# A change to a kernel

A Trainium2 kernel in raw Bass. Each change is traced through the code before it is run; then its result is given, and at the end why.

## The inputs

The reference program's inputs, by name, type and shape:

~~~text
x: float32 [32, 128, 128]
ctx_1024: float32 [32, 77, 128]
L0_attn_Wq: float32 [128, 128]
L0_attn_bq: float32 [128]
L0_attn_Wk: float32 [128, 128]
L0_attn_bk: float32 [128]
L0_attn_Wv: float32 [128, 128]
L0_attn_bv: float32 [128]
L0_attn_gamma: float32 [128]
L0_attn_beta: float32 [128]
L0_xattn_Wq: float32 [128, 128]
L0_xattn_bq: float32 [128]
L0_xattn_Wk: float32 [128, 128]
L0_xattn_bk: float32 [128]
L0_xattn_Wv: float32 [128, 128]
L0_xattn_bv: float32 [128]
L0_xattn_Wo: float32 [128, 128]
L0_xattn_bo: float32 [128]
L0_ffn_router_w: float32 [128, 16]
L0_ffn_router_b: float32 [16]
L0_ffn_w1: float32 [16, 128, 256]
L0_ffn_b1: float32 [16, 256]
L0_ffn_w2: float32 [16, 256, 128]
L0_ffn_b2: float32 [16, 128]
~~~

## The kernel

This version passes the check below. Parts that the changes do not touch are left out, as marked.

~~~python
from contextlib import ExitStack
import numpy as np
import concourse.bass as bass
from concourse import mybir
ALU = mybir.AluOpType
ACT = mybir.ActivationFunctionType
AX = mybir.AxisListType
F32 = mybir.dt.float32
F16 = mybir.dt.float16
P = 128
B = 4
SEQS = 32
GROUPS = SEQS // B
T = B * P
CTX = 77
HEADS = 16
HD = 8
BLK = 4
E = 16
# ... lines 20 to 26 stand in the diff
MAX_SCALE = 64.0
SETS = 4
MAX_ROWS = (3, 7)
SPREAD = 16 * (2 * 3 * BLK + 2)
FAR = -3.0e38
THETA = 10000.0
def constants():
    half = np.arange(0, P, 2, dtype=np.float32)
    inv = (np.float32(1.0) / np.float32(THETA) ** (half / np.float32(P))).astype(np.float32)
    ang = (np.arange(P, dtype=np.float32)[:, None] * inv).astype(np.float32)
    cos, sin = np.cos(ang).astype(np.float32), np.sin(ang).astype(np.float32)
    cos2, sin2 = np.repeat(cos, 2, axis=1), np.repeat(sin, 2, axis=1)
    ident = np.eye(P, dtype=np.float32)
    sin_t = sin2.T.copy()
# ... lines 41 to 43 left out
    head_of = (ch[:, None] // HD == np.arange(HEADS)[None, :]).astype(np.float32)
    max_rows = np.zeros((P, 1), np.float32)
    for row in MAX_ROWS:
        max_rows[row::32] = -MAX_SCALE
    cols = dict(ident=ident, cos=cos2, sin_neg=-sin, sin=sin, cos_t=cos2.T, sin_t=sin_t,
                same_head=same_head, head_of=head_of,
                max_rows=max_rows)
    at, where = 0, {}
    for k, v in cols.items():
        where[k] = (at, v.shape[1])
        at += v.shape[1]
    return np.ascontiguousarray(np.concatenate(list(cols.values()), axis=1), np.float32), where
PE_AT = dict(x_t=0, q=2, kv01=7, kv23=7, k_mean=16, kv=21, den=27, out=32, cx_t=44, v1=46, x1_t=48,
             k=50, q_x=50, scores=(10, 12, 13, 16), max_t=20, scores_t=(24, 30, 36, 40), values=(36,
# ... lines 58 to 70 stand in the diff
ACT_EARLY = dict(x_t=0, q=3, kv23=6, cx_t=44, x1_t=51, k=51, q_x=58, max_t=23, scores_t=(27, 30, 32,
                 42), ao_t=48, x2_t=63)
DVE_EARLY = dict(q=5, kv01=5, kv23=6, k_rot=8, k_mean=10, kv=19, den=25, out=31, norm1=34, norm2=36,
                 x1=42, v1=44, v_high=53, k=49, q_x=53, scores=(9, 12, 13, 14), max=20, parts=(28,
# ... lines 75 to 83 stand in the diff
    with ctx:
        def sb(name, shape, dt=F32):
            return ctx.enter_context(nc.sbuf_tensor(name, shape, dt))
        def sem(name):
            return ctx.enter_context(nc.semaphore(name))
        cst = sb("cst", [P, consts.shape[1]])
        def c_(name):
            a, n = where[name]
            return cst[:, a:a + n]
        ident = c_("ident")
        ident16 = sb("ident16", [P, P], F16)
        mean_col = sb("mean_col", [P, 1])
        half_pow = sb("half_pow", [P, B])
        w_in = sb("w_in", [P, 3, P])
        wq_t = sb("wq_t", [P, P])
        wkv_t = sb("wkv_t", [P, 2, P])
        xw = sb("xw", [P, 4, P])
        wide = sb("wide", [P, 6, P])
        rb = sb("rb", [P, E])
        bq = sb("bq", [P, 1])
        xbq = sb("xbq", [P, 1])
        xbk = sb("xbk", [P, 1])
        rw = sb("rw", [P, E])
        rwh = sb("rwh", [P, E], F16)
        rwl = sb("rwl", [P, E], F16)
        b1_in = sb("b1_in", [E * HALF, P])
        b1 = sb("b1", [P, E, HALF])
        b2 = sb("b2", [E, P])
        w_stage = sb("w_stage", [P, E * HID])
# ... lines 113 to 120 stand in the diff
        cx_t = sb("cx_t", [P, B * CTX])
        qg = sb("qg", [P, T])
        q = sb("q", [P, T])
        q_cos = sb("q_cos", [P, T])
        q_swap = sb("q_swap", [P, T])
        q_sin = sb("q_sin", [P, T])
        qr = sb("qr", [P, T])
        kb = sb("kb", [P, B, P])
        v = sb("v", [P, B, P])
        kg = sb("kg", [P, B, P])
        k_cos = sb("k_cos", [P, B, P])
        k_sin = sb("k_sin", [P, B, P])
        kr = sb("kr", [P, B, P])
        k_mean = sb("k_mean", [P, B, HEADS])
# ... lines 135 to 144 left out
        x1_t = sb("x1_t", [P, T])
        v1 = sb("v1", [CTX, B, HEADS, HD])
        v_hl = sb("v_hl", [CTX, B, HEADS, 2, HD + 1], F16)
        kx = sb("kx", [P, 2, B * CTX], F16)
        qx = sb("qx", [P, 2, T], F16)
        k_rep = sb("k_rep", [P, BLK, B * CTX], F16)
        q_rep = sb("q_rep", [P, BLK, T], F16)
        zero_rows = sb("zero_rows", [4, BLK, T], F16)
        mx = sb("mx", [P, B, HEADS])
        mx_hl = sb("mx_hl", [P, B, 2, HEADS], F16)
        mx_t = sb("mx_t", [2 * HEADS, B * P], F16)
        prob_h = sb("prob_h", [CTX, 2, HEADS * P], F16)
        prob_l = sb("prob_l", [CTX, 2, HEADS * P], F16)
# ... lines 158 to 160 left out
        ao_t = sb("ao_t", [P, T])
# ... lines 162 to 164 left out
        mv = sb("mv", [P, 4, B, 2])
        ve = sb("ve", [P, 4, B])
        rstd = sb("rstd", [P, 4, B])
        x2h = sb("x2h", [P, T], F16)
        x2l = sb("x2l", [P, T], F16)
        x2 = sb("x2", [P, B, P])
        lg = sb("lg", [P, B, E + 8])
        top = sb("top", [P, B, 8])
        cut = sb("cut", [P, B, E + 8])
        chosen = sb("chosen", [P, B, E])
        lgm = sb("lgm", [P, B, E])
        th = sb("th", [P, B, E])
        num = sb("num", [P, B, E])
        dnm = sb("dnm", [P, B, E])
# ... lines 179 to 196 stand in the diff
        bH = ps[:, 6:8, :]
        names = """ld_id ld_c ld_b1 ld_wide ld_xwide ld_xw ld_b ld_in ld_w1 ld_w2 ld_x ld_cx ld_swap ld_rep ld_mx st_out
            i_ones i_idb i_rows i_wt i_wtc i_b1t i_b2 i_wh i_ws i_wl i_rw i_rwl i_v1 i_lg
            x_tp x_tc q_p qg q q_cos q_sin qr kv01_p kv23_p kb v kg k_cos k_sin kr
            k_mean_p k_mean kv_p kv d_p den z out_p oz res x_beta
            st1 ag1 ve1 rs1 resg y1 st2 ag2 ve2 rs2 x1
# ... lines 203 to 219 stand in the diff
            return min(n, GROUPS) if isinstance(n, int) else n
        x_dram = A["x"].rearrange("(g b) n c -> g n b c", b=B)
        cx_dram = A["ctx_1024"].rearrange("(g b) n c -> g n b c", b=B)
        out_dram = out.rearrange("(g b) n c -> g n b c", b=B)
        def row(name):
            return A[name].rearrange("(a n) -> a n", a=1)
        block = ctx.enter_context(nc.Block())
        @block.sync
        def _(sp):
            def load_x(a):
                since(sp, "res", a)
                since(sp, "x_beta", a)
                sp.dma_start(x[:, :, :], x_dram[a]).then_inc(s["ld_x"], 16)
            def load_cx(a):
                since(sp, "cx_tp", a)
                sp.dma_start(cx[:, :, :], cx_dram[a]).then_inc(s["ld_cx"], 16)
            def swap(a):
                since(sp, "q", a + 1)
                since(sp, "q_sin", a)
                sp.dma_start(q_swap[0::2, :], q[1::2, :]).then_inc(s["ld_swap"], 16)
                sp.dma_start(q_swap[1::2, :], q[0::2, :]).then_inc(s["ld_swap"], 16)
            def spread(a):
                since(sp, "t_p", B * a)
                sp.wait_ge(s["i_rows"], 6)
                for to, parts, low_set, high, low in ((k_rep, kx, 1, "kxh", "kxl"), (q_rep, qx, 2, "qxh", "qxl")):
                    for n in (0, 3 - low_set, low_set):
                        since(sp, low if n == low_set else high, a + 1)
# ... lines 247 to 254 left out
            def store(f):
                since(sp, "fin", f + 1)
                sp.dma_start(out_dram[f], fin[:, :, :]).then_inc(s["st_out"], 16)
# ... lines 258 to 289 left out
        def _(pool):
# ... lines 291 to 296 left out
            pool.dma_start(b2[:, :], A["L0_ffn_b2"]).then_inc(s["i_b2"], 16)
# ... lines 298 to 304 left out
            pool.memset(lg[:, :, E:E + 8], FAR).then_inc(s["i_lg"], 1)
# ... lines 306 to 310 left out
            def linear(a, p):
                if p == at["x_beta"]:
# ... lines 313 to 315 left out
                    pool.tensor_tensor(x_beta[:, :, :], x[:, :, :], wide[:, 3:4, :].broadcast_to([P, B, P]), ALU.add).then_inc(s["x_beta"], 1)
                if p == at["k_rot"]:
# ... lines 318 to 320 left out
                    pool.tensor_tensor(kr[:, :, :], k_cos[:, :, :], k_sin[:, :, :], ALU.add).then_inc(s["kr"], 1)
                if p == at["q_rot"]:
                    since(pool, "q_cos", a + 1)
                    since(pool, "q_sin", a + 1)
                    since(pool, "out_p", a)
                    pool.tensor_tensor(qr[:, :], q_cos[:, :], q_sin[:, :], ALU.add).then_inc(s["qr"], 1)
                if p == at["res"]:
                    since(pool, "oz", a + 1)
                    pool.tensor_tensor(res[:, :, :], oz[:, :, :], x[:, :, :], ALU.add).then_inc(s["res"], 1)
# ... lines 330 to 333 left out
            def entry(a, p):
                if p == at["v_low"]:
                    since(pool, "vh", a + 1)
                    pool.tensor_tensor(v_hl[:, :, :, 1, 0:HD], v1[:, :, :, :], v_hl[:, :, :, 0, 0:HD], ALU.subtract).then_inc(s["vl"], 1)
            def cross(g, p):
                if p == at["x1"]:
                    since(pool, "x1", g + 1)
                    pool.wait_ge(s["ld_xwide"], 16 * 3)
                    since(pool, "y2", g)
                    pool.tensor_tensor(x1_bo[:, :, :], x1[:, :, :], wide[:, 5:6, :].broadcast_to([P, B, P]), ALU.add).then_inc(s["x1_bo"], 1)
                for b in range(B):
                    if p == at["parts"][b]:
                        n = B * g + b
                        since(pool, "prob_h", n + 1)
                        since(pool, "av_p", n - 1)
                        c = slice(0, POOL_COLS)
                        pool.tensor_tensor(prob_l[:, b % 2, c], prob[:, b % 2, c], prob_h[:, b % 2, c], ALU.subtract).then_inc(s["low_pool"], 1)
                if p == at["x2"]:
                    power(2, g, "ve3", "rs3")
# ... lines 353 to 372 stand in the diff
                            linear(a, p)
# ... lines 374 to 381 stand in the diff
            with pool.Fori(1, GROUPS - 2) as f:
                body(f, f + 1, f + 2)
            body(GROUPS - 2, GROUPS - 1, None)
            body(GROUPS - 1, None, None)
            power(3, GROUPS - 1, "ve4", "rs4")
        @block.scalar
        def _(act):
            at = ACT_EARLY
            act.dma_start(ident, consts[:, 0:P]).then_inc(s["ld_id"], 16)
            for i, n in enumerate(("L0_attn_Wq", "L0_attn_Wk", "L0_attn_Wv")):
# ... lines 392 to 400 stand in the diff
            act.copy(wkv_t[:, :, :], bA[:, P:3 * P].rearrange("p (i n) -> p i n", i=2)).then_inc(s["i_wtc"], 1)
# ... lines 402 to 412 stand in the diff
                        act.activation(k_rep[:, i, :], cst[:, 0:B * CTX], ACT.Identity, bias=c_("max_rows"), scale=0.0).then_inc(s["i_rows"], 1)
                    act.wait_ge(s["i_rw"], 16)
                    act.activation(rwh[:, :], rw[:, :], ACT.Copy, scale=WS).then_inc(s["i_rwl"], 1)
            def linear(a, p):
                if p == at["x_t"]:
                    since(act, "x_tp", a + 1)
                    act.copy(x_t[:, :], bE).then_inc(s["x_tc"], 1)
                if p == at["q"]:
                    since(act, "q_p", a + 1)
                    act.wait_ge(s["ld_b"], 16 * 3)
                    since(act, "q", a)
                    act.activation(qg[:, :], bE, ACT.Gelu, bias=bq[:, :]).then_inc(s["qg"], 1)
                if p == at["kv23"]:
                    since(act, "kb", 2 * (a + 1))
# ... lines 427 to 429 left out
                    act.activation(kg[:, :, :], kb[:, :, :], ACT.Gelu).then_inc(s["kg"], 1)
            def entry(a, p):
                if p == at["cx_t"]:
                    since(act, "cx_tp", a + 1)
                    act.copy(cx_t[:, :], bC[:, 0:B * CTX]).then_inc(s["cx_tc"], 1)
                if p == at["x1_t"]:
                    since(act, "x1_tp", a + 1)
                    act.copy(x1_t[:, :], bC).then_inc(s["x1_tc"], 1)
                if p == at["k"]:
                    since(act, "k_p", a + 1)
                    since(act, "ld_rep", SPREAD * a)
                    act.activation(kx[:, 0, :], bD[:, 0:B * CTX], ACT.Identity, bias=xbk[:, :]).then_inc(s["kxh"], 1)
                if p == at["q_x"]:
                    since(act, "q_xp", a + 1)
                    act.activation(qx[:, 0, :], bC, ACT.Identity, bias=xbq[:, :]).then_inc(s["qxh"], 1)
            def cross(g, p):
                if p == at["max_t"]:
                    since(act, "mxt_p", g + 1)
                    since(act, "ld_mx", 2 * 16 * g)
                    act.copy(mx_t[:, :], bA[0:2 * HEADS, 0:B * P // 2].bitcast(F16)).then_inc(s["mxt_c"], 1)
                for b in range(B):
                    n = B * g + b
                    if p == at["scores_t"][b]:
# ... lines 453 to 455 left out
                        act.wait_ge(s["i_wl"], 4)
                        act.activation(prob[:, b % 2, :].rearrange("p (r n) -> p r n", r=4), ps[0:CTX, 0:4, :],
                                       ACT.Exp, scale=float(HD) ** -0.5).then_inc(s["prob"], 1)
                if p == at["ao_t"]:
                    since(act, "ao_tp", g + 1)
                    act.copy(ao_t[:, :], bA).then_inc(s["ao_tc"], 1)
                if p == at["x2_t"]:
                    since(act, "x2_tp", g + 1)
                    since(act, "h_p", HALF * E * g)
                    since(act, "lg_p", g)
                    act.copy(x2h[:, :], bA).then_inc(s["x2h"], 1)
            def router(f, p):
                if p == at["weights"]:
                    since(act, "lgm", f + 1)
                    act.activation(th[:, :, :], lgm[:, :, :], ACT.Tanh, scale=0.5).then_inc(s["th"], 1)
                if p == at["c_t"]:
                    since(act, "cw_tp", f + 1)
                    act.copy(cw_t[:, :], ps[0:E, 4, :]).then_inc(s["cw_tc"], 1)
            def gelu(f, e):
                n = E * f + e
# ... lines 476 to 487 stand in the diff
                for e in range(E):
# ... lines 489 to 496 stand in the diff
                            linear(a, p)
# ... lines 498 to 505 stand in the diff
            body(None, 0, 1)
            body(0, 1, 2)
            with act.Fori(1, GROUPS - 2) as f:
                body(f, f + 1, f + 2)
            body(GROUPS - 2, GROUPS - 1, None)
            body(GROUPS - 1, None, None)
        @block.tensor
        def _(pe):
            at = PE_EARLY
            pe.wait_ge(s["ld_id"], 16)
            pe.wait_ge(s["ld_in"], 16 * 3)
            for i in range(3):
                m = pe.transpose(bA[:, i * P:(i + 1) * P], w_in[:, i, :], ident)
            m.then_inc(s["i_wt"], 1)
            def linear(a, p):
                if p == at["x_t"]:
# ... lines 522 to 524 left out
                    since(pe, "acc_b2", a - 2)
                    for b in range(B):
                        m = pe.transpose(bE[:, b * P:(b + 1) * P], x[:, b, :], ident)
                    m.then_inc(s["x_tp"], 1)
                if p == at["q"]:
                    pe.wait_ge(s["i_wtc"], 2)
                    since(pe, "x_tc", a + 1)
                    pe.matmul(bE, wq_t[:, :], x_t[:, :], start=True, stop=True).then_inc(s["q_p"], 1)
                for j in range(2):
                    if p == at[("kv01", "kv23")[j]]:
# ... lines 535 to 538 left out
                        for b in range(2):
                            m = pe.matmul(bE[:, b * 2 * P:(b + 1) * 2 * P], x_t[:, (2 * j + b) * P:(2 * j + b + 1) * P],
                                          wkv_t[:, :, :], start=True, stop=True)
                        m.then_inc(s[("kv01_p", "kv23_p")[j]], 1)
                if p == at["k_mean"]:
# ... lines 544 to 546 left out
                    for b in range(B):
                        m = pe.matmul(bE[:, b:b + 1], kg[:, b, :], mean_col[:, :], start=True, stop=True)
                    m.then_inc(s["k_mean_p"], 1)
                if p == at["kv"]:
                    since(pe, "kr", a + 1)
                    since(pe, "k_mean", a + 1)
                    for b in range(B):
                        m = pe.matmul(bE[:, b * P:(b + 1) * P], kr[:, b, :], v[:, b, :], start=True, stop=True)
                    m.then_inc(s["kv_p"], 1)
                if p == at["den"]:
                    since(pe, "kv", a + 1)
                    for b in range(B):
                        m = pe.matmul(bE[:, b * HEADS:(b + 1) * HEADS], q[:, b * P:(b + 1) * P], k_mean[:, b, :], start=True, stop=True)
                    m.then_inc(s["d_p"], 1)
                if p == at["out"]:
                    since(pe, "den", a + 1)
                    since(pe, "qr", a + 1)
                    for b in range(B):
                        m = pe.matmul(bE[:, b * P:(b + 1) * P], qr[:, b * P:(b + 1) * P], kv[:, b, :], start=True, stop=True)
# ... lines 566 to 591 left out
            def cross(g, p):
                if p == at["max_t"]:
                    since(pe, "mxl", g + 1)
                    pe.wait_ge(s["i_idb"], 1)
                    for b in range(B):
                        m = pe.transpose(bA[0:2 * HEADS, b * P // 2:(b + 1) * P // 2].bitcast(F16), mx_hl[:, b, :, :], ident16[:, :])
                    m.then_inc(s["mxt_p"], 1)
                for b in range(B):
                    if p == at["values"][b]:
                        values(g, b)
# ... lines 602 to 605 left out
                if p == at["ao_t"]:
# ... lines 607 to 610 left out
                if p == at["wo"]:
                    since(pe, "ao_tc", g + 1)
                    for b in range(B):
                        m = pe.matmul(bB[:, b * P:(b + 1) * P], ao_t[:, b * P:(b + 1) * P], xw[:, 3, :], start=True, stop=True)
                    m.then_inc(s["wo_p"], 1)
                if p == at["x2_t"]:
# ... lines 617 to 620 left out
            def scores(g, b):
                for half in range(2):
                    if b == 0:
                        since(pe, "lg", g)
# ... lines 625 to 643 left out
            def values(g, b):
# ... lines 645 to 653 left out
                for r in range(4):
                    for i in range(BLK):
                        c, to = (4 * r + i) * P, 2 * W * (4 * i + r)
                        pe.matmul(bE[:, to:to + 2 * W], prob_h[:, b % 2, c:c + P], v_hl[:, b, 4 * i + r, :, :], start=True, stop=False)
                        m = pe.matmul(bE[:, to:to + W], prob_l[:, b % 2, c:c + P], v_hl[:, b, 4 * i + r, 0, :], start=False, stop=True)
                m.then_inc(s["av_p"], 1)
            def router(f, p):
                if p == at["logits"]:
# ... lines 662 to 670 left out
                    m.then_inc(s["lg_p"], 1)
                if p == at["c_t"]:
                    since(pe, "cw", f + 1)
                    since(pe, "av", B * min_groups(f + 2))
                    for b in range(B):
                        m = pe.transpose(ps[0:E, 4, b * P:(b + 1) * P], cw[:, b, :], ident)
                    m.then_inc(s["cw_tp"], 1)
                if p == at["b2"]:
                    since(pe, "cw_tc", f + 1)
                    pe.wait_ge(s["i_b2"], 16)
                    for b in range(B):
                        m = pe.matmul(bE[:, b * P:(b + 1) * P], cw_t[:, b * P:(b + 1) * P], b2[:, :], start=True, stop=True)
                    m.then_inc(s["b2_p"], 1)
            def first(f, e):
                n = E * f + e
                if e == 0:
                    since(pe, "x2l", f + 1)
                for h in range(HALF):
                    since(pe, "gelu", HALF * (n - 1) + h + 1)
                    wh, wl = w1h[:, e, h * P:(h + 1) * P], w1l[:, e, h * P:(h + 1) * P]
                    pe.matmul(bH[:, h, :], wh, x2h[:, :], start=True, stop=False)
                    pe.matmul(bH[:, h, :], wh, x2l[:, :], start=False, stop=False)
# ... lines 693 to 707 stand in the diff
                at = PE_EARLY if f is None else PE_AT
                for e in range(E):
                    for p in range(PLACES * e, PLACES * (e + 1)):
                        if f is not None and e > 0 and p % PLACES == at["next"]:
                            first(f, e)
                        if a is not None:
                            linear(a, p)
                            entry(a, p)
                        if g is not None:
                            cross(g, p)
                        if f is not None and p % PLACES == at["second"]:
                            if e >= LAG:
                                second(f, e - LAG)
                            elif not first_group(f):
                                second(f - 1, E - LAG + e)
                        if f is not None:
                            if p == at["first"]:
                                first(f, 0)
                            router(f, p)
            body(None, None, 0)
            pe.wait_ge(s["ld_b1"], 16)
# ... lines 729 to 735 stand in the diff
            body(GROUPS - 2, GROUPS - 1, None)
            body(GROUPS - 1, None, None)
            for e in range(E - LAG, E):
                second(GROUPS - 1, e)
        @block.vector
        def _(dve):
            at = DVE_EARLY
            def low_router():
                dve.wait_ge(s["i_rwl"], 1)
                dve.scalar_tensor_tensor(out=rwl[:, :], in0=rw[:, :], scalar=WS, in1=rwh[:, :], op0=ALU.mult, op1=ALU.subtract).then_inc(s["i_rwl"], 1)
            def static_wait():
                dve.wait_ge(s["ld_c"], 16)
            def wide_b(ap, n=B):
                return ap.rearrange("p (a n) -> p a n", a=1).broadcast_to([P, n, ap.shape[1]])
            def by_seq(ap):
                return ap[:, :].rearrange("p (b n) -> p b n", b=B)
            def moments(k, src, g, used, st, ag, vn, eps):
# ... lines 753 to 762 left out
                dve.tensor_scalar(ve[:, k, :], mv[:, k, :, 1], eps, None, ALU.add).then_inc(s[vn], 1)
            def linear(a, p):
                if p == at["q"]:
# ... lines 766 to 769 left out
                    dve.tensor_scalar(q[:, :], qg[:, :], 0.21, None, ALU.add).then_inc(s["q"], 1)
                    since(dve, "q", a + 1)
                    since(dve, "qr", a)
                    dve.tensor_tensor(by_seq(q_cos), by_seq(q), wide_b(c_("cos_t")), ALU.mult).then_inc(s["q_cos"], 1)
                for j in range(2):
                    if p == at[("kv01", "kv23")[j]]:
# ... lines 776 to 780 left out
                        both = bE.rearrange("p (b i n) -> p b i n", b=2, i=2)
                        dve.tensor_tensor(kb[:, 2 * j:2 * j + 2, :], both[:, :, 0, :], wide_b(wide[:, 0, :], 2), ALU.add).then_inc(s["kb"], 1)
                        dve.tensor_tensor(v[:, 2 * j:2 * j + 2, :], both[:, :, 1, :], wide_b(wide[:, 1, :], 2), ALU.add).then_inc(s["v"], 1)
                if p == at["k_rot"]:
                    since(dve, "kg", a + 1)
                    since(dve, "kr", a)
                    dve.scalar_tensor_tensor(out=k_cos[:, :, :], in0=kg[:, :, :], scalar=0.21, in1=wide_b(c_("cos")), op0=ALU.add, op1=ALU.mult).then_inc(s["k_cos"], 1)
                    for to, name in ((0, "sin_neg"), (1, "sin")):
                        dve.scalar_tensor_tensor(out=k_sin[:, :, to::2], in0=kg[:, :, 1 - to::2], scalar=0.21, in1=wide_b(c_(name)),
                                                 op0=ALU.add, op1=ALU.mult).then_inc(s["k_sin"], 1)
                if p == at["q_sin"]:
                    since(dve, "ld_swap", 2 * 16 * (a + 1))
                    since(dve, "qr", a)
                    dve.tensor_tensor(by_seq(q_sin), by_seq(q_swap), wide_b(c_("sin_t")), ALU.mult).then_inc(s["q_sin"], 1)
                if p == at["k_mean"]:
                    since(dve, "k_mean_p", a + 1)
                    since(dve, "d_p", a)
                    dve.scalar_tensor_tensor(out=k_mean[:, :, :], in0=bE[:, 0:B].rearrange("p (b a) -> p b a", a=1).broadcast_to([P, B, HEADS]),
                                             scalar=0.21, in1=wide_b(c_("head_of")), op0=ALU.add, op1=ALU.mult).then_inc(s["k_mean"], 1)
                if p == at["kv"]:
                    since(dve, "kv_p", a + 1)
                    since(dve, "out_p", a)
                    dve.tensor_tensor(kv[:, :, :], by_seq(bE), wide_b(c_("same_head")), ALU.mult).then_inc(s["kv"], 1)
                if p == at["den"]:
                    since(dve, "d_p", a + 1)
                    dve.tensor_scalar(den[:, :], bE[:, 0:B * HEADS], 1e-6, None, ALU.add).then_inc(s["den"], 1)
                    since(dve, "den", a + 1)
                    since(dve, "oz", a)
                    dve.reciprocal(z[:, :], den[:, :]).then_inc(s["z"], 1)
                if p == at["out"]:
# ... lines 811 to 813 left out
                    dve.tensor_tensor(oz[:, :, :].rearrange("p b (h d) -> p (b h) d", d=HD), bE.rearrange("p (n d) -> p n d", d=HD),
                                      z[:, :].rearrange("p (n a) -> p n a", a=1).broadcast_to([P, B * HEADS, HD]), ALU.mult).then_inc(s["oz"], 1)
                if p == at["norm1"]:
                    since(dve, "res", a + 1)
                    moments(0, res, a, "y1", "st1", "ag1", "ve1", 1e-12)
                    for b in range(B):
                        m = dve.scalar_tensor_tensor(out=resg[:, b, :], in0=res[:, b, :], scalar=mv[:, 0, b, 0:1], in1=wide[:, 2, :],
                                                     op0=ALU.subtract, op1=ALU.mult)
                    m.then_inc(s["resg"], 1)
                if p == at["norm2"]:
# ... lines 824 to 827 left out
                    for b in range(B):
                        m = dve.scalar_tensor_tensor(out=y1[:, b, :], in0=resg[:, b, :], scalar=rstd[:, 0, b:b + 1], in1=x_beta[:, b, :],
                                                     op0=ALU.mult, op1=ALU.add)
# ... lines 831 to 833 left out
                if p == at["x1"]:
# ... lines 835 to 837 left out
                    for b in range(B):
                        m = dve.tensor_scalar(x1[:, b, :], y1[:, b, :], mv[:, 1, b, 0:1], rstd[:, 1, b:b + 1], ALU.subtract, ALU.mult)
                    m.then_inc(s["x1"], 1)
            def entry(a, p):
                if p == at["v1"]:
# ... lines 843 to 845 left out
                    dve.tensor_tensor(v1[:, :, :, :].rearrange("p b h d -> p b (h d)"), bD[0:CTX, :].rearrange("p (b n) -> p b n", b=B),
                                      wide[0:CTX, 4:5, :].broadcast_to([CTX, B, P]), ALU.add).then_inc(s["v1"], 1)
# ... lines 848 to 851 left out
                if p == at["k"]:
                    since(dve, "kxh", a + 1)
                    since(dve, "ld_rep", SPREAD * a)
                    dve.scalar_tensor_tensor(out=kx[:, 1, :], in0=bD[:, 0:B * CTX], scalar=xbk[:, :], in1=kx[:, 0, :],
                                             op0=ALU.add, op1=ALU.subtract).then_inc(s["kxl"], 1)
                if p == at["q_x"]:
                    since(dve, "qxh", a + 1)
                    since(dve, "ld_rep", SPREAD * a)
                    dve.scalar_tensor_tensor(out=qx[:, 1, :], in0=bC, scalar=xbq[:, :], in1=qx[:, 0, :],
                                             op0=ALU.add, op1=ALU.subtract).then_inc(s["qxl"], 1)
            def cross(g, p):
                if p == at["max"]:
                    since(dve, "mx", 2 * B * (g + 1))
                    since(dve, "mxt_p", g)
                    dve.tensor_scalar(mx_hl[:, :, 0, :], mx[:, :, :], 1.0 / MAX_SCALE, None, ALU.mult).then_inc(s["mxh"], 1)
                    since(dve, "mxh", g + 1)
                    dve.scalar_tensor_tensor(out=mx_hl[:, :, 1, :], in0=mx[:, :, :], scalar=1.0 / MAX_SCALE, in1=mx_hl[:, :, 0, :],
                                             op0=ALU.mult, op1=ALU.subtract).then_inc(s["mxl"], 1)
                for b in range(B):
# ... lines 871 to 878 left out
                    if p == at["parts"][b]:
# ... lines 880 to 883 left out
                        c = slice(POOL_COLS, HEADS * P)
                        dve.tensor_tensor(prob_l[:, b % 2, c], prob[:, b % 2, c], prob_h[:, b % 2, c], ALU.subtract).then_inc(s["low_dve"], 1)
                    if p == at["values"][b]:
                        normalize(g, b)
                if p == at["wo"]:
# ... lines 889 to 891 left out
                    dve.tensor_tensor(y2[:, :, :], by_seq(bB), x1_bo[:, :, :], ALU.add).then_inc(s["y2"], 1)
                    since(dve, "y2", g + 1)
                    moments(2, y2, g, "x2n", "st3", "ag3", "ve3", 1e-5)
                if p == at["x2"]:
                    since(dve, "rs3", g + 1)
                    since(dve, "x2_tp", g)
                    if not (isinstance(g, int) and g == 0):
                        since(dve, "comb", E * (g - 1) + 1)
                    for b in range(B):
                        m = dve.tensor_scalar(x2n[:, b, :], y2[:, b, :], mv[:, 2, b, 0:1], rstd[:, 2, b:b + 1], ALU.subtract, ALU.mult)
                    m.then_inc(s["x2n"], 1)
                if p == at["x2_t"]:
                    since(dve, "x2h", g + 1)
                    dve.tensor_tensor(x2l[:, :], bA, x2h[:, :], ALU.subtract).then_inc(s["x2l"], 1)
            def normalize(g, b):
# ... lines 907 to 910 left out
                dve.tensor_reduce(av[:, :, :], bE[:, 0:2 * W * HEADS].rearrange("p (h t d) -> p h d t", t=2, d=W),
                                  AX.X, ALU.add).then_inc(s["av"], 1)
                since(dve, "av", n + 1)
                dve.reciprocal(rs[:, :], av[:, :, HD]).then_inc(s["rs_"], 1)
                since(dve, "rs_", n + 1)
                since(dve, "ao_tp", g)
                dve.tensor_tensor(ao[:, b, :].rearrange("p (h d) -> p h d", d=HD), av[:, :, 0:HD],
                                  rs[:, :].rearrange("p (h a) -> p h a", a=1).broadcast_to([P, HEADS, HD]), ALU.mult).then_inc(s["ao"], 1)
            def router(f, p):
                if p == at["logits"]:
                    since(dve, "lg_p", f + 1)
                    dve.wait_ge(s["i_lg"], 1)
                    since(dve, "chosen", f)
                    since(dve, "lgm", f)
                    dve.scalar_tensor_tensor(out=lg[:, :, 0:E], in0=bA[:, 0:B * E].rearrange("p (b e) -> p b e", b=B), scalar=1.0 / WS,
                                             in1=wide_b(rb[:, :]), op0=ALU.mult, op1=ALU.add).then_inc(s["lg"], 1)
                    static_wait()
                    since(dve, "lg", f + 1)
                    since(dve, "cut", f)
                    for b in range(B):
                        m = dve.max(top[:, b, :], lg[:, b, :])
                    m.then_inc(s["top"], 1)
                    since(dve, "top", f + 1)
                    since(dve, "th", f)
                    dve.tensor_tensor(lgm[:, :, :], lg[:, :, 0:E], top[:, :, 0:1].broadcast_to([P, B, E]), ALU.subtract).then_inc(s["lgm"], 1)
                    since(dve, "lgm", f + 1)
                    dve.memset(top[:, :, TOPK:8], FAR).then_inc(s["topx"], 1)
                    static_wait()
                    since(dve, "topx", f + 1)
                    for b in range(B):
                        m = dve.match_replace(cut[:, b, :], top[:, b, :], lg[:, b, :], -FAR)
                    m.then_inc(s["cut"], 1)
                    since(dve, "cut", f + 1)
                    since(dve, "pm", f)
                    dve.tensor_tensor(chosen[:, :, :], cut[:, :, 0:E], lg[:, :, 0:E], ALU.not_equal).then_inc(s["chosen"], 1)
                if p == at["weights"]:
                    since(dve, "th", f + 1)
                    since(dve, "chosen", f + 1)
                    dve.tensor_scalar(dnm[:, :, :], th[:, :, :], -1.0, 1.0, ALU.mult, ALU.add).then_inc(s["dnm"], 1)
                    dve.scalar_tensor_tensor(out=num[:, :, :], in0=th[:, :, :], scalar=1.0, in1=chosen[:, :, :], op0=ALU.add, op1=ALU.mult).then_inc(s["num"], 1)
                    since(dve, "dnm", f + 1)
                    dve.reciprocal(rdn[:, :, :], dnm[:, :, :]).then_inc(s["rdn"], 1)
                    since(dve, "rdn", f + 1)
                    since(dve, "num", f + 1)
                    dve.tensor_tensor(pm[:, :, :], num[:, :, :], rdn[:, :, :], ALU.mult).then_inc(s["pm"], 1)
# ... lines 956 to 964 stand in the diff
                    since(dve, "cw_tp", f)
                    dve.tensor_tensor(cw[:, :, :], pm[:, :, :], rps[:, :].rearrange("p (b a) -> p b a", a=1).broadcast_to([P, B, E]), ALU.mult).then_inc(s["cw"], 1)
# ... lines 967 to 977 stand in the diff
                if e == 0:
                    since(dve, "cw", f + 1)
                    since(dve, "x2n", f + 1)
                since(dve, "comb", n)
                since(dve, "acc_b2", f + 1 if PLACES * (e + LAG) + at["combine"] >= at["b2"] else f)
                for b in range(B):
                    m = dve.scalar_tensor_tensor(out=(acc_all if e == E - 1 else acc)[:, b, :], in0=bY[:, b * P:(b + 1) * P],
                                                 scalar=cw[:, b, e:e + 1], in1=(acc if e else x2n)[:, b, :], op0=ALU.mult, op1=ALU.add)
                m.then_inc(s["comb"], 1)
            def sum_moments(f):
                since(dve, "comb", E * (f + 1))
                moments(3, acc_all, f, "fin", "st4", "ag4", "ve4", 1e-5)
            def finish(f):
                since(dve, "rs4", f + 1)
                since(dve, "st_out", 16 * f)
                for b in range(B):
                    m = dve.tensor_scalar(fin[:, b, :], acc_all[:, b, :], mv[:, 3, b, 0:1], rstd[:, 3, b:b + 1], ALU.subtract, ALU.mult)
                m.then_inc(s["fin"], 1)
            def body(f, g, a):
                nonlocal at
# ... lines 998 to 1005 stand in the diff
                            linear(a, p)
                            entry(a, p)
                        if g is not None:
                            cross(g, p)
                        if f is not None and p % PLACES == at["combine"]:
                            if e >= LAG:
                                combine(f, e - LAG)
                            elif not first_group(f):
                                combine(f - 1, E - LAG + e)
                        if f is not None and p == at["sums"] and not first_group(f):
                            sum_moments(f - 1)
                        if f is not None and p == at["finish"] and not first_group(f):
                            finish(f - 1)
            body(None, None, 0)
# ... lines 1020 to 1026 left out
            for e in range(E - LAG, E):
                combine(GROUPS - 1, e)
            sum_moments(GROUPS - 1)
            finish(GROUPS - 1)
# ... lines 1031 to 1051 left out
~~~

## The check

Each version is built for the chip and then run in the instruction-level simulator with its race detector on. The run must end, and the outputs must be finite and agree with the reference within bounds. A version can fail by a data race, a semaphore race, a deadlock, NaN or inf, wrong values, a read of memory that it has not written, or a refusal by the build. The simulator fills memory that was never written with NaN and refuses most reads of bytes that still belong to an earlier tile.

## Change 1, to the kernel above

~~~diff
--- before.py
+++ after.py
@@ -20,7 +20,7 @@
 HID = 256
 HALF = HID // P
 TOPK = 4
-LAG = 3
+LAG = 2
 RING = 4
 PLACES = 4
 WS = 256.0
@@ -58,13 +58,13 @@
              40, 44, 48), ao_t=49, wo=53, x2_t=63, logits=1, c_t=48, b2=59, first=1, next=0,
              second=0)
 ACT_AT = dict(x_t=0, q=4, kv23=10, cx_t=44, x1_t=45, k=49, q_x=50, max_t=20, scores_t=(24, 29, 37,
-              40), ao_t=48, x2_t=63, weights=2, c_t=50, gelu=0, high=2)
+              40), ao_t=48, x2_t=63, weights=2, c_t=50, gelu=0)
 DVE_AT = dict(q=2, kv01=4, kv23=5, k_rot=11, k_mean=15, kv=23, den=27, out=31, norm1=35, norm2=39,
               x1=44, v1=48, v_high=53, k=50, q_x=52, scores=(10, 12, 14, 16), max=20, parts=(30, 34,
-              39, 42), values=(35, 40, 44, 48), wo=54, x2=59, x2_t=63, logits=1, weights=6, cw=9,
-              b2=58, high=2, combine=0, finish=14, q_sin=14, sums=10)
+              39, 42), values=(35, 40, 44, 48), wo=54, x2=59, x2_t=63, logits=1, weights=6, cw=8,
+              b2=58, combine=0, finish=14, q_sin=14, sums=10)
 POOL_AT = dict(x_beta=4, k_rot=11, q_rot=11, res=31, norm1=32, norm2=38, x1=7, v_low=53, parts=(28,
-               35, 38, 38), x2=53, low=0, finish=10)
+               35, 38, 38), x2=53, finish=10)
 PE_EARLY = dict(x_t=0, q=3, kv01=4, kv23=8, k_mean=11, kv=21, den=25, out=29, cx_t=44, v1=46,
                 x1_t=47, k=49, q_x=53, scores=(12, 12, 13, 15), max_t=23, scores_t=(25, 29, 35, 39),
                 values=(34, 37, 41, 48), ao_t=48, wo=48, x2_t=63)
@@ -75,9 +75,8 @@
                  33, 37, 39), values=(36, 39, 41, 48), wo=48, x2=50, x2_t=63, q_sin=10)
 POOL_EARLY = dict(x_beta=0, k_rot=10, q_rot=18, res=25, norm1=32, norm2=35, x1=3, v_low=51,
                   parts=(26, 33, 37, 43), x2=50)
-HIGH_BY_ACT = (1, 2, 3, 4, 8, 10, 11, 12, 13, 14)
-HIGH_W = (14, 15, 16, 17, 84, 85, 86, 93)
-LOW_W = (14, 18, 25, 19, 74, 86, 86, 95)
+HIGH_W = (14, 15, 16, 17)
+LOW_W = (14, 18, 25, 19)
 POOL_COLS = 1280
 def build(nc, A, consts, where, out):
     ctx = ExitStack()
@@ -113,8 +112,7 @@
         prob = w_stage[0:CTX, :].rearrange("p (t n) -> p t n", t=2)
         w1h = sb("w1h", [P, E, HID], F16)
         w1l = sb("w1l", [P, E, HID], F16)
-        w2h = sb("w2h", [P, E, HALF, P], F16)
-        w2l = sb("w2l", [P, E, HALF, P], F16)
+        w2 = sb("w2", [P, E, HALF, P])
         x = sb("x", [P, B, P])
         cx = sb("cx", [CTX, B, P])
         x_t = sb("x_t", [P, T])
@@ -179,18 +177,14 @@
         rdn = sb("rdn", [P, B, E])
         pm = sb("pm", [P, B, E])
         ps_ = sb("ps_", [P, B])
-        ps2 = sb("ps2", [P, B])
         rps = sb("rps", [P, B])
         cw = sb("cw", [P, B, E])
         cw_t = sb("cw_t", [E, T])
         acc = sb("acc", [P, B, P])
         acc_all = sb("acc_all", [P, B, P])
-        g32 = sb("g32", [P, 2, HALF, T])
-        ghl = sb("ghl", [P, 2, RING, HALF, T], F16)
-        gh, gl = ghl[:, 0], ghl[:, 1]
-        stages = [w_stage[:, :], ghl[:, :, :, :, :].rearrange("p i r h t -> p (i r h t)").bitcast(F32)]
-        w_high = [w1h[:, :, :].rearrange("p e n -> p (e n)"), w2h[:, :, :, :].rearrange("p e h n -> p (e h n)")]
-        w_low = [w1l[:, :, :].rearrange("p e n -> p (e n)"), w2l[:, :, :, :].rearrange("p e h n -> p (e h n)")]
+        g32 = sb("g32", [P, RING, HALF, T])
+        w_high = w1h[:, :, :].rearrange("p e n -> p (e n)")
+        w_low = w1l[:, :, :].rearrange("p e n -> p (e n)")
         fin = sb("fin", [P, B, P])
         ps = ctx.enter_context(nc.psum_tensor("ps", [P, 8, 512], F32))
         bA, bB, bC, bD, bE, bY = (ps[:, i, :] for i in range(6))
@@ -203,17 +197,12 @@
             cx_tp cx_tc v1_p v1 vh vl x1_bo x1_tp x1_tc k_p kxh kxl q_xp qxh qxl
             s_p mx mxh mxl mxt_p mxt_c t_p prob prob_h low_pool low_dve av_p av rs_ ao
             ao_tp ao_tc wo_p y2 st3 ag3 ve3 rs3 x2n x2_tp x2h x2l
-            lg_p lg top topx cut chosen lgm th num dnm rdn pm ps_ ps2 rps cw cw_tp cw_tc b2_p acc_b2
-            h_p gelu hi_act hi_dve lo y_p comb st4 ag4 ve4 rs4 fin""".split()
+            lg_p lg top topx cut chosen lgm th num dnm rdn pm ps_ rps cw cw_tp cw_tc b2_p acc_b2
+            h_p gelu y_p comb st4 ag4 ve4 rs4 fin""".split()
         s = {n: sem("s_" + n) for n in names}
         def since(eng, name, n):
             if not (isinstance(n, int) and n <= 0):
                 eng.wait_ge(s[name], n)
-        def made_high(eng, f, e):
-            mine = [i for i in range(E) if (i in HIGH_BY_ACT) == (e in HIGH_BY_ACT)]
-            since(eng, "hi_act" if e in HIGH_BY_ACT else "hi_dve", len(mine) * f + mine.index(e) + 1)
-        def used_high(eng, f, e):
-            since(eng, "y_p", E * f + e - RING + 1)
         def first_group(f):
             return isinstance(f, int) and f == 0
         def min_groups(n):
@@ -353,20 +342,14 @@
             def low_weights(p):
                 for n, place in enumerate(LOW_W):
                     if p == place:
-                        c = slice(n % 4 * E * HID // 4, (n % 4 + 1) * E * HID // 4)
+                        c = slice(n * E * HID // 4, (n + 1) * E * HID // 4)
                         pool.wait_ge(s["i_ws"], n + 1)
-                        pool.tensor_tensor(w_low[n // 4][:, c], stages[n // 4][:, c], w_high[n // 4][:, c], ALU.subtract).then_inc(s["i_wl"], 1)
-            def low(f, e):
-                n = E * f + e
-                made_high(pool, f, e)
-                pool.tensor_tensor(gl[:, e % RING, :, :], g32[:, e % 2, :, :], gh[:, e % RING, :, :], ALU.subtract).then_inc(s["lo"], 1)
+                        pool.tensor_tensor(w_low[:, c], w_stage[:, c], w_high[:, c], ALU.subtract).then_inc(s["i_wl"], 1)
             def body(f, g, a):
                 nonlocal at
                 at = POOL_EARLY if f is None else POOL_AT
                 for e in range(E):
                     for p in range(PLACES * e, PLACES * (e + 1)):
-                        if f is not None and p % PLACES == at["low"]:
-                            low(f, e)
                         if f is not None and p == at["finish"] and not first_group(f):
                             power(3, f - 1, "ve4", "rs4")
                         if a is not None:
@@ -374,8 +357,8 @@
                             entry(a, p)
                         if g is not None:
                             cross(g, p)
-                        if f is None:
-                            low_weights(p if g is None else p + PLACES * E)
+                        if f is None and g is None:
+                            low_weights(p)
             body(None, None, 0)
             body(None, 0, 1)
             body(0, 1, 2)
@@ -392,9 +375,9 @@
                 act.dma_start(w_in[:, i, :], A[n]).then_inc(s["ld_in"], 16)
             act.dma_start(cst[:, P:], consts[:, P:]).then_inc(s["ld_c"], 16)
             act.dma_start(b1_in[:, :], A["L0_ffn_b1"].rearrange("e (h n) -> (e h) n", h=HALF)).then_inc(s["ld_b1"], 16)
-            act.dma_start(stages[0].rearrange("p (e n) -> p e n", e=E),
+            act.dma_start(w_stage[:, :].rearrange("p (e n) -> p e n", e=E),
                           A["L0_ffn_w1"].rearrange("e c n -> c e n")).then_inc(s["ld_w1"], 16)
-            act.dma_start(stages[1].rearrange("p (e h n) -> p e h n", e=E, h=HALF),
+            act.dma_start(w2[:, :, :, :],
                           A["L0_ffn_w2"].rearrange("e (h i) n -> i e h n", h=HALF)).then_inc(s["ld_w2"], 16)
             act.wait_ge(s["i_wt"], 1)
             act.copy(wq_t[:, :], bA[:, 0:P]).then_inc(s["i_wtc"], 1)
@@ -402,11 +385,11 @@
             def high_weights(p):
                 for n, place in enumerate(HIGH_W):
                     if p == place:
-                        c = slice(n % 4 * E * HID // 4, (n % 4 + 1) * E * HID // 4)
-                        act.wait_ge(s[("ld_w1", "ld_w2")[n // 4]], 16)
-                        act.activation(w_high[n // 4][:, c], stages[n // 4][:, c], ACT.Copy, scale=WS).then_inc(s["i_wh"], 1)
+                        c = slice(n * E * HID // 4, (n + 1) * E * HID // 4)
+                        act.wait_ge(s["ld_w1"], 16)
+                        act.activation(w_high[:, c], w_stage[:, c], ACT.Copy, scale=WS).then_inc(s["i_wh"], 1)
                         act.wait_ge(s["i_wh"], n + 1)
-                        act.activation(stages[n // 4][:, c], stages[n // 4][:, c], ACT.Copy, scale=WS).then_inc(s["i_ws"], 1)
+                        act.activation(w_stage[:, c], w_stage[:, c], ACT.Copy, scale=WS).then_inc(s["i_ws"], 1)
                 if p == HIGH_W[3] + 1:
                     act.wait_ge(s["ld_c"], 16)
                     for i in range(BLK):
@@ -476,12 +459,8 @@
                 for h in range(HALF):
                     since(act, "h_p", HALF * n + h + 1)
                     if h == 0:
-                        since(act, "lo", n - 1)
-                    act.activation(g32[:, e % 2, h, :], bH[:, h, :], ACT.Gelu, bias=b1[:, e, h:h + 1], scale=1.0 / WS).then_inc(s["gelu"], 1)
-            def high(f, e):
-                since(act, "gelu", HALF * (E * f + e + 1))
-                used_high(act, f, e)
-                act.copy(gh[:, e % RING, :, :], g32[:, e % 2, :, :]).then_inc(s["hi_act"], 1)
+                        since(act, "y_p", n - RING + 1)
+                    act.activation(g32[:, e % RING, h, :], bH[:, h, :], ACT.Gelu, bias=b1[:, e, h:h + 1], scale=1.0 / WS).then_inc(s["gelu"], 1)
             def body(f, g, a):
                 nonlocal at
                 at = ACT_EARLY if f is None else ACT_AT
@@ -489,8 +468,6 @@
                     for p in range(PLACES * e, PLACES * (e + 1)):
                         if f is not None and p % PLACES == at["gelu"]:
                             gelu(f, e)
-                        if f is not None and p % PLACES == at["high"] and e in HIGH_BY_ACT:
-                            high(f, e)
                         if f is not None:
                             router(f, p)
                         if a is not None:
@@ -498,8 +475,8 @@
                             entry(a, p)
                         if g is not None:
                             cross(g, p)
-                        if f is None:
-                            high_weights(p if g is None else p + PLACES * E)
+                        if f is None and g is None:
+                            high_weights(p)
             body(None, None, 0)
             act.wait_ge(s["i_b1t"], 1)
             act.copy(b1[:, :, :], bA[:, 3 * P:3 * P + E * HALF].rearrange("p (e h) -> p e h", h=HALF)).then_inc(s["i_wtc"], 1)
@@ -693,15 +670,12 @@
                     pe.matmul(bH[:, h, :], wl, x2h[:, :], start=False, stop=True).then_inc(s["h_p"], 1)
             def second(f, e):
                 n = E * f + e
-                since(pe, "lo", n + 1)
+                since(pe, "gelu", HALF * (n + 1))
                 since(pe, "comb", n)
                 for b in range(B):
                     for h in range(HALF):
-                        o = bY[:, b * P:(b + 1) * P]
-                        ghb, glb = gh[:, e % RING, h, b * P:(b + 1) * P], gl[:, e % RING, h, b * P:(b + 1) * P]
-                        pe.matmul(o, ghb, w2h[:, e, h, :], start=(h == 0), stop=False)
-                        pe.matmul(o, ghb, w2l[:, e, h, :], start=False, stop=False)
-                        m = pe.matmul(o, glb, w2h[:, e, h, :], start=False, stop=(h == HALF - 1))
+                        m = pe.matmul(bY[:, b * P:(b + 1) * P], g32[:, e % RING, h, b * P:(b + 1) * P], w2[:, e, h, :],
+                                      start=(h == 0), stop=(h == HALF - 1))
                 m.then_inc(s["y_p"], 1)
             def body(f, g, a):
                 nonlocal at
@@ -729,7 +703,8 @@
             pe.wait_ge(s["i_wtc"], 2)
             pe.transpose(bA[:, 3 * P:3 * P + E * HALF], b1_in[:, :], ident[0:E * HALF, 0:E * HALF]).then_inc(s["i_b1t"], 1)
             body(None, 0, 1)
-            pe.wait_ge(s["i_wl"], 8)
+            pe.wait_ge(s["i_wl"], 4)
+            pe.wait_ge(s["ld_w2"], 16)
             body(0, 1, 2)
             with pe.Fori(1, GROUPS - 2) as f:
                 body(f, f + 1, f + 2)
@@ -956,9 +931,7 @@
                     since(dve, "pm", f + 1)
                     dve.tensor_reduce(ps_[:, :], pm[:, :, :], AX.X, ALU.add).then_inc(s["ps_"], 1)
                     since(dve, "ps_", f + 1)
-                    dve.tensor_scalar(ps2[:, :], ps_[:, :], WS, None, ALU.mult).then_inc(s["ps2"], 1)
-                    since(dve, "ps2", f + 1)
-                    dve.reciprocal(rps[:, :], ps2[:, :]).then_inc(s["rps"], 1)
+                    dve.reciprocal(rps[:, :], ps_[:, :]).then_inc(s["rps"], 1)
                 if p == at["cw"]:
                     since(dve, "rps", f + 1)
                     since(dve, "comb", E * f)
@@ -967,11 +940,7 @@
                 if p == at["b2"]:
                     since(dve, "b2_p", f + 1)
                     since(dve, "comb", E * f + -((at["combine"] - p) // PLACES) - LAG)
-                    dve.scalar_tensor_tensor(out=acc[:, :, :], in0=by_seq(bE), scalar=WS, in1=acc[:, :, :], op0=ALU.mult, op1=ALU.add).then_inc(s["acc_b2"], 1)
-            def high(f, e):
-                since(dve, "gelu", HALF * (E * f + e + 1))
-                used_high(dve, f, e)
-                dve.tensor_copy(gh[:, e % RING, :, :], g32[:, e % 2, :, :]).then_inc(s["hi_dve"], 1)
+                    dve.tensor_tensor(acc[:, :, :], by_seq(bE), acc[:, :, :], ALU.add).then_inc(s["acc_b2"], 1)
             def combine(f, e):
                 n = E * f + e
                 since(dve, "y_p", n + 1)
@@ -998,8 +967,6 @@
                 at = DVE_EARLY if f is None else DVE_AT
                 for e in range(E):
                     for p in range(PLACES * e, PLACES * (e + 1)):
-                        if f is not None and p % PLACES == at["high"] and e not in HIGH_BY_ACT:
-                            high(f, e)
                         if f is not None:
                             router(f, p)
                         if a is not None:
~~~

### Trace

1. Hunks in order.
- LAG goes from 3 to 2.
- Place tables: the `high` and `low` keys go, and DVE `cw` moves from 9 to 8.
- `HIGH_BY_ACT` goes; `HIGH_W` and `LOW_W` shrink to four entries.
- `w2h`/`w2l` become one fp32 `w2`. `ps2`, `ghl` and `stages` go, and `g32` grows from 2 slots to RING=4.
- Semaphores `ps2`, `hi_act`, `hi_dve` and `lo` go, with `made_high` and `used_high`.
- Pool loses `low`; `low_weights` covers w1 only, in the first body.
- ACT loads w2 directly, `high_weights` covers w1 only, `gelu` waits on `y_p`, and `high` goes.
- PE `second` becomes two fp32 matmuls per sequence into bY (bank 5). The wait on `i_wl` becomes 4, and a `ld_w2` wait is added.
- DVE: `rps` comes straight from `ps_`, `acc_b2` becomes a plain add, and `high` goes.

2. Space per partition. Before, w2h+w2l took 16384 B, g32 8192 B and ghl 16384 B. After, w2 is 16·2·128·4 = 16384 B and g32 is 4·2·512·4 = 16384 B. The total falls by 8192 B, plus `ps2`.

3. Who writes `w2` before its first read? The DMA `act.dma_start(w2[:, :, :, :], ...)` increments `ld_w2` by 16. PE has `pe.wait_ge(s["ld_w2"], 16)` before `body(0, 1, 2)`, and the first `second` comes inside that body. The full 16 means that all the data landed. The destination [P,16,2,128] matches the source order `i e h n`, and `w2` no longer shares bytes with a gelu buffer.

4. w1 parts. The new guard `f is None and g is None` holds only in `body(None, None, 0)`, with p from 0 to 63. ACT places 14 to 17 and the router setup at 18 occur once. Pool runs n=0 at 14, n=1 at 18, n=3 at 19 and n=2 at 25, each behind `i_ws` ≥ n+1. Does the odd order matter? Only the total of 4 is awaited, by PE and by ACT before `prob` overwrites `w_stage`. All four quarters are then read, since only Pool's four subtractions raise `i_wl`. Each slice is 1024 columns, so 4 cover E·HID=4096.

5. The gelu ring. The write is `act.activation(g32[:, e % RING, h, :], bH[:, h, :], ...)`, and its guard at h=0 is `since(act, "y_p", n - RING + 1)`. At n=4 slot 0 is rewritten after `y_p` ≥ 1, so `second` for n=0 has finished. At f=1, e=0 (n=16) the wait is 13, and the last reader of slot 0 was n=12, which brings `y_p` to 13. At n=127 the wait is 124, which covers n=123, the same slot 3. Since 16 is divisible by 4, the slot is n mod 4 across groups. For n=0..3 the slots are fresh, and a wait value ≤ 0 is skipped only when f is the integer 0.

6. Reads of the ring. `second` waits `since(pe, "gelu", HALF * (n + 1))`; n=0 needs 2, which both halves of expert 0 supply. All `gelu` increments come from ACT in order. ScalarE's queue is strict FIFO by the Trainium skill's TensorE page, so count 2(n+1) means both halves of n.

7. Did the removed `lo` and `high` waits also protect bH or b1? PE `first` keeps `since(pe, "gelu", HALF * (n - 1) + h + 1)`: bH[h] is rewritten only after its reader, ACT, increments. ACT wrote `b1` early, and reads it in gelu after `h_p`. That follows PE's `x2l` wait, and DVE's x2l follows ACT's `x2h`, issued after the b1 copy. The order is carried by semaphores without `lo`.

8. bY, bank 5. For each b, h=0 has start=True and h=1 accumulates at once. A later b's start clears bits over the whole bank by the PSUM page, but the earlier groups are complete and data stay. `since(pe, "comb", n)` keeps the next write behind DVE's read, and `since(dve, "y_p", n + 1)` orders the read. The operands are fp32 SBUF [128,128] on both sides with a 128-column output, which is legal. The form matches the fp32 matmul rule of one bank or less.

9. Progress with LAG=2. In block e, PE issues `first(f,e)` then `second(f,e-2)`. ACT gelu(e) needs `h_p` of e and `y_p` of e-4, which PE issued in block e-2. PE second(e-2) needs gelu of e-2, already implied by first(e), and comb through e-3, issued by DVE in block e-1. DVE combine(e-2) needs that PE second. No edge points forward. Across the boundary, e=0 and e=1 run experts 14 and 15 of f-1. For the integer f=0 they are skipped, and the tail `range(E - LAG, E)` runs 14 and 15 of the last group.

10. `cw` timing. combine(f,0) now falls at p=8, the same place as `cw`. Is `cw` issued first? The DVE body calls `router(f, p)` before the combine block, so yes, and combine waits `since(dve, "cw", f + 1)`. `cw` itself waits comb ≥ 16f; combine(f-1,15) sits at e=1, p=4, earlier. `weights` at 6 also precedes it. The overwritten `cw` has no remaining reader, because expert 15 is done and `cw_tp` ≥ f is awaited.

11. b2. At DVE p=58: -((0-58)//4) - 2 = 15-2 = 13, so comb ≥ 16f+13. combine(f,12) at p=56 supplies the thirteenth. The next, e=13 at p=60, satisfies 4·15 ≥ 58, so it waits `acc_b2` ≥ f+1; e=12 has 56 < 58 and waits f. Experts 14 and 15 wait the same f+1 with their own group passed. DVE at 58 awaits `b2_p`, which PE issues at 59. Could PE be stuck before that? At 56 PE needs comb 16f+12, from DVE p=52. The b2 matmul needs `cw_tc` from ACT place 50. ACT's gelu at 56 needs `y_p` of expert 10, issued at PE 48. No cycle.

12. End of group. `sums` at 10 waits comb 16(f) for f-1, whose combine(15) is at p=4. Pool `power` at 10 follows `ve4`, and DVE `finish` at 14 follows. `x2` at 59 waits comb E(g-1)+1, from p=8. All are behind in the order.

13. Scaling. Formerly y carried WS and cw carried 1/WS. Now y is unscaled and cw = pm/ps_. The bias term was bE·WS with cw/WS; now it is bE alone. These agree. w1 keeps WS, undone by `scale=1.0 / WS` in gelu. `reciprocal(rps, ps_)` has its own wait on `ps_`. The `acc_b2` add takes one PSUM input and one SBUF input, which VectorE allows.

14. Leftovers. No printed line still names `lo`, `ps2`, `stages`, `gh` or `at["high"]`. PE's wait on `i_wl` 8 was stronger. The printed consumers of w1h and w1l need only 4; the waits in the logits block (662 to 670) are left out and cannot be checked.

15. Weighing. No fault was met. The riskiest new access is ACT's gelu write over a `g32` slot that the fp32 `second` reads; `since(act, "y_p", n - RING + 1)` closes it. The tightest placement, `cw` against combine(f,0) at p=8, is closed by the router call coming first. The forecast is that the version passes, with small doubt left for the left-out lines.

Verdict before the run: it passes the check (chance of passing: 90 in 100).

### Result

The version passed the check. It also gave the right result on a Trainium2 chip.

## Why change 1 passed

A near version deadlocked:

~~~text
DeadlockException: Deadlock detected!
simulate(): machine quiescent with 37 timeline(s) still parked — deadlock:
  core 0 I-153: parked on SemWait { wait: SyncWait { sync_type: semaphore, id: 188, ant_name: Some("s_mxt_c"), wait_mode: sem_ge_imm, wait_value: Some(2), wait_reg: None }, receive_overhead_ns: 0 }
  core 0 I-1794: parked on SemWait { wait: SyncWait { sync_type: semaphore, id: 184, ant_name: Some("s_mx"), wait_mode: sem_ge_imm, wait_value: Some(9), wait_reg: None }, receive_overhead_ns: 29 }
~~~

From that version to this one:

~~~diff
--- before.py
+++ after.py
@@ -62,5 +62,5 @@
 DVE_AT = dict(q=2, kv01=4, kv23=5, k_rot=11, k_mean=15, kv=23, den=27, out=31, norm1=35, norm2=39,
               x1=44, v1=48, v_high=53, k=50, q_x=52, scores=(10, 12, 14, 16), max=20, parts=(30, 34,
-              39, 42), values=(35, 40, 44, 48), wo=54, x2=59, x2_t=63, logits=1, weights=6, cw=9,
+              39, 42), values=(35, 40, 44, 48), wo=54, x2=59, x2_t=63, logits=1, weights=6, cw=8,
               b2=58, combine=0, finish=14, q_sin=14, sums=10)
 POOL_AT = dict(x_beta=4, k_rot=11, q_rot=11, res=31, norm1=32, norm2=38, x1=7, v_low=53, parts=(28,
~~~

The change could most easily have broken at the first combine of a group. With LAG=2, `combine(f, e - LAG)` first runs at e=2, place 8, where it meets `since(dve, "cw", f + 1)`. The increment of `cw` comes from the same DVE stream, in the `if p == at["cw"]` block. With `cw=8`, the body calls `router(f, p)` before the combine block in the same place, so the increment is issued first.

With `cw=9`, DVE reaches the wait at place 8 and the only instruction that can satisfy it stands later in its own stream. With the former LAG=3 the first combine fell at place 12, which protected `cw=9`.

The two printed entries, of 37 parked timelines, name neither `s_cw` nor the DVE wait on it. It fits as a consequence: `s_mx` needs 9, one more than group 0's 2·B = 8, and `s_mxt_c` needs 2. Both likely belong to group 1, whose DVE work at `scores=(10, ...)` and `max=20` lies behind place 8 in `body(0, 1, 2)`. The one differing line fixes the cause. The rule comes from the code: one in-order stream cannot wait for its own later increment.

The trace in hindsight. The forecast was right. Step 10 decided it: it placed `cw` and combine(f,0) both at 8 and closed the pair by the router call coming first; the near run bears this out. Step 14 left open the logits block, whose lines are left out; the pass settles that for the simulator, and the right result on the chip agrees. The recounts hold: ring wait 13 at n=16, 124 at n=127, comb 16f+13 at place 58, and 8192 B saved.

To carry over. When a pipeline lag is shortened in a kernel that places instructions by number, recompute the place of the first consumer and check that each increment it waits on from its own engine is issued earlier, counting the call order inside a shared place.
